# A change to a kernel

A Trainium2 kernel in raw Bass. Each change is traced through the code before it is run; then its result is given, and at the end why.

## The inputs

From the reference program:

~~~python
kernel_name = 'mk_adaln_d1_jaxref_r8_a8bb87'
~~~

The reference program's inputs, by name, type and shape:

~~~text
L0_attn_hidden_states: float32 [8, 512, 128]
L0_attn_in_proj_w: float32 [512, 128]
L0_attn_conv_w: float32 [256, 1, 4]
L0_attn_conv_b: float32 [256]
L0_attn_x_proj_w: float32 [40, 256]
L0_attn_dt_w: float32 [256, 8]
L0_attn_dt_b: float32 [256]
L0_attn_A_log: float32 [256, 16]
L0_attn_D: float32 [256]
L0_attn_out_proj_w: float32 [128, 256]
L0_ffn_router_w: float32 [128, 8]
L0_ffn_router_b: float32 [8]
L0_ffn_sw1: float32 [128, 256]
L0_ffn_sb1: float32 [256]
L0_ffn_sw2: float32 [256, 128]
L0_ffn_sb2: float32 [128]
L0_ffn_rw1: float32 [8, 128, 256]
L0_ffn_rb1: float32 [8, 256]
L0_ffn_rw2: float32 [8, 256, 128]
L0_ffn_rb2: float32 [8, 128]
L0_c: float32 [8, 128]
L0_wmod: float32 [128, 768]
~~~

## The kernel

This version passes the check below. Parts that the changes do not touch are left out, as marked.

~~~python
from contextlib import ExitStack
import concourse.bass as bass
from concourse import mybir
F32 = mybir.dt.float32
F32R = mybir.dt.float32r
ALU = mybir.AluOpType
ACT = mybir.ActivationFunctionType
AX = mybir.AxisListType
B, L, DM = 8, 512, 128
DI = 2 * DM
NS = 16
R = 8
KC = 4
E, H = 8, 256
P = 128
NT = L // P
Q = DI // P
HQ = H // P
NG = 4
NC = NS // NG
CH = NC * Q
M_UP = (E + 1) * HQ
GROUPS = 2
EG = E // GROUPS
DOWNS = GROUPS * NT
UN = 2 * CH
NU = NG // 2
EPS = 1e-5
GATE_MIN = 0.25
STATE_RING = 4
DECAY_RING = 8
AHEAD = 6
BC_RING = 2
MIX_AT = {8: (0,), 9: (1,), 10: (2,), 11: (3, 4), 12: (5,), 13: (6, 7)}
ROW_RB1, ROW_SB1, ROW_CONVB, ROW_DTB, ROW_D, ROWS = 0, 16, 18, 20, 22, 24
SA, CA, GA, SB, CB, GB = range(6)
class Batch:
    def __init__(self, index, parity):
        self.i = index
        self.p = parity
def adaln_mamba_moe_kernel(nc, x, in_proj_w, conv_w, conv_b, x_proj_w, dt_w, dt_b, a_log, d_skip,
                           out_proj_w, router_w, router_b, sw1, sb1, sw2, sb2, rw1, rb1, rw2, rb2,
                           cond, wmod, out):
    bc_dram = nc.dram_tensor("bc_rows", [B, 2 * NS, L], F32).ap()
    with ExitStack() as ctx:
        def sb(name, shape, dtype=F32):
            return ctx.enter_context(nc.sbuf_tensor(name, shape, dtype))
        def sem(name):
            return ctx.enter_context(nc.semaphore(name))
        ident = sb("ident", [P, P])
        conv_in_wT = sb("conv_in_wT", [P, Q, KC, P])
        z_wT = sb("z_wT", [P, DI])
        xp_wT = sb("xp_wT", [P, Q, 2 * NS + R])
        small_w = sb("small_w", [P, Q * P])
        out_wT = sb("out_wT", [P, Q, DM])
        router_sb = sb("router_sb", [P, E])
        router_bias = sb("router_bias", [P, E])
        up_hi = sb("up_hi", [P, E + 1, H], F32R)
        up_lo = sb("up_lo", [P, E + 1, H], F32R)
        down_w = sb("down_w", [P, E + 1, HQ, DM])
# ... lines 61 to 63 left out
        gateT = sb("gateT", [P, 2, B])
# ... lines 65 to 67 left out
        before = sb("before", [P, E, E], mybir.dt.bfloat16)
# ... lines 69 to 76 left out
        state = sb("state", [P, STATE_RING, NU, L])
        bc = sb("bc", [P, BC_RING, 2, NG, L])
        gT_mix = sb("gT_mix", [P, NT * DI])
        g_soft = sb("g_soft", [P, Q, L])
        x1 = sb("x1", [P, NT, DM])
        h2 = sb("h2", [P, L])
        h2_hi = sb("h2_hi", [P, L], F32R)
        h2_lo = sb("h2_lo", [P, L], F32R)
        h1 = sb("h1", [P, M_UP, L])
        w9 = sb("w9", [P, NT, E + 1])
        out_sb = sb("out_sb", [P, NT, DM])
        table_scratch = sb("table_scratch", [P, 4])
        bn = sb("bn", [P, NT, 6])
        mean_var = sb("mean_var", [P, 2, NT, 2])
        rstd = sb("rstd", [P, 2, NT])
        router_stats = sb("router_stats", [P, 2 * NT + 1])
        rmax, rsum = router_stats[:, 0:NT], router_stats[:, NT:2 * NT]
        pace = router_stats[:, 2 * NT:2 * NT + 1]
        gT = gT_mix[:, :].rearrange("p (t c) -> p t c", t=NT)
        mix = gT_mix[:, :].rearrange("p (g e d) -> p g e d", g=2, e=EG)
        gt_eq = gT_mix[:, 0:2 * NT * E * E].rearrange("p (g t e j) -> p g t e j", g=2, t=NT, e=E)
        lg, ex, pr, rank = (gT_mix[:, k * NT * E:(k + 1) * NT * E].rearrange("p (t e) -> p t e", t=NT)
                            for k in range(2 * E, 2 * E + 4))
        xhat2 = out_sb
        turned = h2
        bcdt = rows[0:2 * NS + R, :]
        w9T = rows[64:64 + E + 1, :]
        dt_wT = small_w[0:2 * NS + R, :].rearrange("p (q d) -> p q d", q=Q)
        down_bias = small_w[64:64 + E + 1, 0:DM]
        raw = h1[:, :, :].rearrange("p m t -> p (m t)")
        in_raw = raw[:, 0:4 * DM].rearrange("p (j d) -> p j d", j=4)
        conv_raw = raw[:, 512:512 + Q * KC].rearrange("p (q k) -> p q k", q=Q)
        conv_in_raw = raw[:, 1024:2048].rearrange("p (q k d) -> p q k d", q=Q, k=KC)
        xp_raw = raw[0:2 * NS + R, 2048:2048 + DI]
        dt_raw = raw[:, 2560:2560 + Q * (2 * NS + R)].rearrange("p (q r) -> p q r", q=Q)
        out_raw = raw[:, 3072:3072 + DI]
        vec_raw = raw[0:ROWS, 3584:3584 + P]
# ... lines 114 to 118 left out
        psum = ctx.enter_context(nc.psum_tensor("psum", [P, 8, 512], F32))
        Y = (psum[:, 0, :], psum[:, 1, :])
        IN = psum[:, 2:4, :]
        A = (psum[:, 4, :], psum[:, 5, :])
        OUTP = psum[:, 6, :]
        G_ROWS = psum[:, 6:8, :].rearrange("p a c -> p (a c)")
        MISC = psum[:, 7, :]
        MOD = psum[:, 6, 0:6 * B]
        cond_in = sem("condition_in")
        vec_in = sem("vectors_in")
        taps_in = sem("convolution_in")
        proj_in = sem("projections_in")
        experts_in = sem("experts_in")
        x_in = sem("x_in")
        x1_in = sem("residual_in")
        bc_stored = sem("bc_stored")
        b_in = [sem(f"b_in{i}") for i in range(BC_RING)]
        c_in = [sem(f"c_in{i}") for i in range(BC_RING)]
        out_stored = sem("out_stored")
        const_made = sem("const_made")
        raw_ready = sem("conv_scaled")
        set_mm = sem("setup_matmul")
        set_ev = sem("setup_evacuated")
        cond_silu = sem("cond_silu")
        gate_steps = sem("gate_steps")
        a_exp = sem("a_exp")
        bn_done = sem("bn_done")
        stats_done = sem("stats_done")
        rstd_eps = sem("rstd_eps")
        rstd_done = sem("rstd_done")
        xhat_done = sem("xhat_done")
        xT_done = sem("xT_done")
# ... lines 151 to 168 left out
        scan_done = sem("scan_done")
        read_done = sem("readout_done")
# ... lines 171 to 180 left out
        stats2_done = sem("stats2_done")
        rstd2_eps = sem("rstd2_eps")
        rstd2_done = sem("rstd2_done")
# ... lines 184 to 194 left out
        w9_done = sem("weights_done")
        w9T_mm = sem("weights_transposed")
        w9T_done = sem("weightsT_done")
        up_done = sem("up_done")
        gelu_done = sem("gelu_done")
        down_done = sem("down_done")
        shared_done = sem("shared_done")
# ... lines 202 to 205 left out
        out_done = sem("out_done")
# ... lines 207 to 209 left out
        block = ctx.enter_context(nc.Block())
        def z_bank(n, half):
            return Y[half] if n.i == 0 else A[half]
        def skip_rows(b):
            return gT_mix[:, :].rearrange("p (q t) -> p q t", q=Q) if b.i == 0 else skip
        def units_after(b, u):
            return b.i * UN + (u + 1)
        def unit(u):
            return u // (2 * Q), (u // 2) % Q, NU * (u % 2)
        CONSTS = 8
        EXPERT_LOADS = 8 * 16
        MM_COND, MM_MOD, MM_TAPS, MM_PROJ, MM_VEC = range(1, 6)
        EV_MOD, EV_TAPS, EV_PROJ, EV_VEC = range(1, 5)
        def mixed_after(a, j):
            return mixmul_done, DOWNS * a.i + j + 1
        UP_RING = (A[0], A[1], OUTP)
        def is_last(b):
            return isinstance(b.i, int) and b.i == B - 1
        def residual_tile(b):
            return x_sb[:, :, :] if is_last(b) else x1[:, :, :]
        def pipeline(eng, slots, setup=None):
            slots(None, None, None, Batch(0, 0))
            if setup:
                setup()
            slots(None, None, Batch(0, 0), Batch(1, 1))
            for i in range(B + 1):
                slots(*(Batch(k, k % 2) if 0 <= k < B else None for k in (i, i - 1, i + 1, i + 2)))
        @block.sync
        def _(sp):
            first = [
                (taps_in, in_raw, in_proj_w.rearrange("(j p) d -> p j d", p=P)),
                (taps_in, conv_raw, conv_w.rearrange("(q p) o k -> p q (o k)", p=P)),
                (proj_in, xp_raw[0:2 * NS, :], x_proj_w[R:R + 2 * NS, :]),
                (proj_in, xp_raw[2 * NS:2 * NS + R, :], x_proj_w[0:R, :]),
                (proj_in, out_raw, out_proj_w),
            ]
            experts = [
                (router_sb[:, :], router_w),
                (router_bias[:, :], router_b.partition_broadcast(P)),
                (up_raw[:, 0:E, :], rw1.rearrange("e d h -> d e h")),
# ... lines 250 to 254 left out
            ]
            sp.dma_start(x_sb[:, :, :], x[0].rearrange("(t p) d -> p t d", p=P)).then_inc(x_in, 16)
            for arrived, dst, src in first:
                sp.dma_start(dst, src).then_inc(arrived, 16)
            sp.wait_ge(const_made, CONSTS)
            sp.dma_start(dt_raw[:, :, 2 * NS:2 * NS + R],
                         dt_w.rearrange("(q p) r -> p q r", p=P)).then_inc(proj_in, 16)
            for dst, src in experts:
                sp.dma_start(dst, src).then_inc(experts_in, 16)
            def load_bc(b, pair):
                slot = pair % BC_RING
                for which, arrived in enumerate((b_in[slot], c_in[slot])):
                    if not (isinstance(b.i, int) and b.i * NC + pair < BC_RING):
                        sp.wait_ge(read_done if which else input_done,
                                   units_after(b, 2 * Q * (pair - BC_RING) + 2 * Q - 1))
                    src = bc_dram[b.i, which * NS + pair * NG:which * NS + (pair + 1) * NG, :]
                    sp.dma_start(bc[:, slot, which, :, :].rearrange("p n t -> p (n t)"),
                                 src.rearrange("n t -> (n t)").partition_broadcast(P)
                                 ).then_inc(arrived, 16)
            def load_x(m):
                sp.dma_start(x_sb[:, :, :], x[m.i].rearrange("(t p) d -> p t d", p=P)
                             ).then_inc(x_in, 16)
            def load_residual(b):
                sp.dma_start(residual_tile(b), x[b.i].rearrange("(t p) d -> p t d", p=P)
                             ).then_inc(x1_in, 16)
            def slots(b, a, n, m):
                first_batch = n and isinstance(n.i, int) and n.i == 0
                if m and first_batch:
                    sp.wait_ge(xT_done, m.i)
                    load_x(m)
                if n:
                    sp.wait_ge(bcdt_done, n.i + 1)
                    sp.dma_start(bc_dram[n.i], bcdt[0:2 * NS, :]).then_inc(bc_stored, 16)
                    sp.wait_ge(bc_stored, n.i * 16 + 16)
                if m and n and not first_batch:
                    load_x(m)
                if b:
                    load_bc(b, 2)
                    load_bc(b, 3)
                if n:
                    load_bc(n, 0)
                if b and is_last(b):
                    sp.wait_ge(xT_done, B)
                    load_residual(b)
                if a:
                    sp.wait_ge(out_done, a.i + 1)
                    sp.dma_start(out[a.i].rearrange("(t p) d -> p t d", p=P),
                                 out_sb[:, :, :]).then_inc(out_stored, 16)
                if b and not is_last(b):
                    load_residual(b)
                if n:
                    load_bc(n, 1)
            pipeline(sp, slots)
            sp.wait_ge(out_stored, 16 * B)
        @block.gpsimd
        def _(pool):
            pool.memset(ident[:, :], 0.0).then_inc(const_made, 1)
            pool.memset(before[:, :, :], 1.0).then_inc(const_made, 1)
            pool.memset(minus_half, -0.5).then_inc(const_made, 1)
            pool.memset(eps_tile, EPS).then_inc(const_made, 1)
            pool.memset(dt_raw, 0.0).then_inc(const_made, 1)
            pool.memset(w9[:, :, :], 1.0).then_inc(const_made, 1)
            pool.wait_ge(const_made, 6)
            pool.affine_select(out=ident[:, :], in_=ident[:, :], pattern=[[-1, P]],
                               compare_op=ALU.not_equal, fill=1.0, base=0,
                               channel_multiplier=1).then_inc(const_made, 1)
            pool.affine_select(out=before[:, :, :], in_=before[:, :, :], pattern=[[1, E], [-1, E]],
                               compare_op=ALU.is_gt, fill=0.0, base=0,
                               channel_multiplier=0).then_inc(const_made, 1)
            def make_rstd(which, stats, eps_added, done, b):
                pool.wait_ge(stats, b.i + 1)
                pool.tensor_tensor(rstd[:, which, :], mean_var[:, which, :, 1], eps_tile,
                                   ALU.add).then_inc(eps_added, 1)
                pool.wait_ge(eps_added, b.i + 1)
                pool.tensor_tensor(rstd[:, which, :], rstd[:, which, :], minus_half,
                                   ALU.pow).then_inc(done, 1)
            def readout(b, u, paced=True):
                pair, q, first = unit(u)
                if u % (2 * Q) == 0:
                    pool.wait_ge(c_in[pair % BC_RING], b.i * 32 + 16 * (pair // BC_RING + 1))
                if paced:
                    pool.wait_ge(input_done, units_after(b, u + 1))
                pool.wait_ge(scan_done, units_after(b, u))
                pool.tensor_tensor(state[:, u % STATE_RING, :, :], state[:, u % STATE_RING, :, :],
                                   bc[:, pair % BC_RING, 1, first:first + NU, :],
                                   ALU.mult).then_inc(read_done, 1)
            def slots(b, a, n, m):
                if a:
                    readout(a, UN - 1, paced=b is not None)
                for u in range(UN - 1):
                    if b:
                        readout(b, u)
                    if a and u == 2:
                        make_rstd(1, stats2_done, rstd2_eps, rstd2_done, a)
                    if m and u == 5:
                        make_rstd(0, stats_done, rstd_eps, rstd_done, m)
            pipeline(pool, slots)
        @block.tensor
        def _(pe):
            pe.wait_ge(const_made, CONSTS)
            pe.wait_ge(cond_in, 32)
            nc.tensor.transpose(psum[:, 2, 0:B], cond_raw, ident[0:B, 0:B]).then_inc(set_mm, 1)
            pe.wait_ge(cond_silu, 1)
            for j, chunk in enumerate((SA, CA, SB, CB, GA, GB)):
                last = nc.tensor.matmul(MOD[:, j * B:(j + 1) * B],
                                        wmod_sb[:, chunk * DM:(chunk + 1) * DM], condT,
                                        start=True, stop=True)
            last.then_inc(set_mm, 1)
            def setup():
                pe.wait_ge(raw_ready, 1)
                for q in range(Q):
                    for k in range(KC):
                        last = nc.tensor.transpose(psum[:, 4 + q, k * P:(k + 1) * P],
                                                   conv_in_raw[:, q, k, :], ident[:, :])
                last.then_inc(set_mm, 1)
                pe.wait_ge(proj_in, 4 * 16)
                for q in range(Q):
                    cols = slice(q * P, (q + 1) * P)
                    nc.tensor.transpose(psum[:, 0, cols], in_raw[:, Q + q, :], ident[:, :])
                    nc.tensor.transpose(psum[:, 0, DI + q * P:DI + (q + 1) * P], out_raw[:, cols],
                                        ident[:, :])
                    nc.tensor.transpose(psum[0:2 * NS + R, 1, cols], dt_raw[:, q, :], ident[:, :])
                    last = nc.tensor.transpose(psum[:, 1, DI + q * 64:DI + q * 64 + 2 * NS + R],
                                               xp_raw[:, cols], ident[0:2 * NS + R, 0:2 * NS + R])
                last.then_inc(set_mm, 1)
                pe.wait_ge(vec_in, 6 * 16)
                nc.tensor.transpose(psum[:, 3, 0:ROWS], vec_raw,
                                    ident[0:ROWS, 0:ROWS]).then_inc(set_mm, 1)
# ... lines 383 to 386 left out
                    pe.wait_ge(zs_done, 2)
                pe.wait_ge(skip_done, Q * b.i + Q)
                for q in range(Q):
                    for t in range(NT):
                        last = nc.tensor.matmul(Y[q][:, t * P:(t + 1) * P],
                                                skip_rows(b)[:, q, t * P:(t + 1) * P],
                                                ident[:, :],
                                                start=(t == 0), stop=False, is_transpose=True,
                                                skip_group_check=True)
                last.then_inc(skip_acc, 1)
            def y_add(b, u):
                _, q, _ = unit(u)
                pe.wait_ge(read_done, units_after(b, u))
                for s in range(NU):
                    for t in range(NT):
                        last = nc.tensor.matmul(Y[q][:, t * P:(t + 1) * P],
                                                state[:, u % STATE_RING, s, t * P:(t + 1) * P],
                                                ident[:, :], start=False,
                                                stop=(u in (UN - 3, UN - 1) and s == NU - 1),
                                                is_transpose=True, skip_group_check=True)
                last.then_inc(yacc_done, 1)
            def x_transpose(m, n, a):
                pe.wait_ge(xhat_done, m.i + 1)
                if a:
                    pe.wait_ge(w9T_done, a.i + 1)
                elif n:
                    pe.wait_ge(bcdt_done, n.i + 1)
# ... lines 414 to 416 left out
            def conv_in(n, q):
                if q == 0:
# ... lines 419 to 421 left out
                    if not (isinstance(n.i, int) and n.i < 3):
                        pe.wait_ge(mixmul_done, DOWNS * (n.i - 2))
                    elif n.i == 2:
                        pe.wait_ge(zs_done, 2 * n.i)
# ... lines 426 to 451 left out
            def dt_proj(n, q):
                pe.wait_ge(bcdt_done, n.i + 1)
                nc.tensor.matmul(A[q], dt_wT[2 * NS:2 * NS + R, q, :],
                                 bcdt[2 * NS:2 * NS + R, :], start=True,
                                 stop=True).then_inc(dt_done, 1)
            def g_transpose(a, n):
                pe.wait_ge(gT_done, a.i + 1)
                if not (isinstance(a.i, int) and a.i == 0):
                    pe.wait_ge(out_done, a.i)
                if n:
                    pe.wait_ge(bcdt_done, n.i + 1)
                else:
                    pe.wait_ge(w9T_done, a.i)
                for q in range(Q):
                    for t in range(NT):
                        last = nc.tensor.transpose(G_ROWS[:, q * L + t * P:q * L + (t + 1) * P],
                                                   gT[:, t, q * P:(q + 1) * P], ident[:, :])
                last.then_inc(g_tr, 1)
            def out_proj(a):
                pe.wait_ge(g_done, a.i + 1)
                for q in range(Q):
                    last = nc.tensor.matmul(OUTP, out_wT[:, q, :], g_soft[:, q, :],
                                            start=(q == 0), stop=(q == Q - 1))
                last.then_inc(oproj_done, 1)
            def att_transpose(a):
                pe.wait_ge(att_done, a.i + 1)
                for t in range(NT):
                    last = nc.tensor.transpose(OUTP[:, t * DM:(t + 1) * DM],
                                               turned[:, t * P:(t + 1) * P], ident[:, :])
                last.then_inc(attT_done, 1)
            def keep_busy(a, n, count):
                if n:
                    pe.wait_ge(zs_done, 2 * n.i + 2)
                else:
                    pe.wait_ge(mixmul_done, DOWNS * a.i)
                for k in range(count):
                    nc.tensor.transpose(A[1][:, 0:P], ident[:, :], ident[:, :])
            def x1_transpose(a):
                pe.wait_ge(xhat2_done, a.i + 1)
                for t in range(NT):
                    last = nc.tensor.transpose(MISC[:, t * P:(t + 1) * P], xhat2[:, t, :], ident[:, :])
                last.then_inc(x1T_done, 1)
            def router(a):
                if isinstance(a.i, int) and a.i == 0:
                    pe.wait_ge(experts_in, EXPERT_LOADS)
                pe.wait_ge(h2_high, a.i + 1)
                for t in range(NT):
                    last = nc.tensor.matmul(MISC[:, t * E:(t + 1) * E], h2[:, t * P:(t + 1) * P],
                                            router_sb[:, :], start=True, stop=True)
                last.then_inc(router_mm, 1)
            def up(a, n, m):
                bank = UP_RING[m % 3]
                if m == 0:
                    if isinstance(a.i, int) and a.i == 0:
                        pe.wait_ge(up_split, 1)
                    pe.wait_ge(h2_split, a.i + 1)
                if m >= 3:
                    pe.wait_ge(gelu_done, M_UP * a.i + m - 2)
                elif m == 2:
                    pe.wait_ge(x1_done, a.i + 1)
                elif n:
                    pe.wait_ge(zs_done, 2 * n.i + m + 1)
                else:
                    pe.wait_ge(mixmul_done, DOWNS * a.i)
                cols = slice((m % HQ) * P, (m % HQ + 1) * P)
                high, low = up_hi[:, m // HQ, cols], up_lo[:, m // HQ, cols]
                nc.tensor.matmul(bank, high, h2_hi[:, :], start=True, stop=False)
                nc.tensor.matmul(bank, high, h2_lo[:, :], start=False, stop=False)
                nc.tensor.matmul(bank, low, h2_hi[:, :], start=False,
                                 stop=True).then_inc(up_done, 1)
            def weights_transpose(a):
                pe.wait_ge(w9_done, a.i + 1)
                pe.wait_ge(lg_step, 3 * a.i + 1)
                for t in range(NT):
                    last = nc.tensor.transpose(MISC[0:E + 1, t * P:(t + 1) * P], w9[:, t, :],
                                               ident[:, :])
                last.then_inc(w9T_mm, 1)
# ... lines 529 to 559 left out
            def acc_transpose(a):
                pe.wait_ge(acc_done, a.i + 1)
                for t in range(NT):
                    last = nc.tensor.transpose(OUTP[:, t * DM:(t + 1) * DM],
                                               turned[:, t * P:(t + 1) * P], ident[:, :])
                last.then_inc(accT_done, 1)
# ... lines 566 to 630 left out
                for u in range(8, UN - 2):
                    for j in MIX_AT[u]:
                        if a and j + 2 < DOWNS:
                            down(a, j + 2)
                        if a:
                            mix_add(a, j)
                    if m and u == 10:
                        x_transpose(m, n, a)
                    if b and u < UN - 3:
                        y_add(b, u - 1)
                if a:
                    acc_transpose(a)
            pipeline(pe, slots, setup)
        @block.scalar
        def _(act):
            loads = [
                (cond_in, cond_raw, cond),
                (cond_in, wmod_sb, wmod),
                (vec_in, vec_raw[ROW_RB1:ROW_SB1, :], rb1.rearrange("e (q p) -> (e q) p", p=P)),
                (vec_in, vec_raw[ROW_SB1:ROW_CONVB, :], sb1.rearrange("(q p) -> q p", p=P)),
                (vec_in, vec_raw[ROW_CONVB:ROW_DTB, :], conv_b.rearrange("(q p) -> q p", p=P)),
                (vec_in, vec_raw[ROW_DTB:ROW_D, :], dt_b.rearrange("(q p) -> q p", p=P)),
                (vec_in, vec_raw[ROW_D:ROWS, :], d_skip.rearrange("(q p) -> q p", p=P)),
                (vec_in, a_raw, a_log.rearrange("(q p) n -> p q n", p=P)),
            ]
# ... lines 656 to 658 left out
            nc.scalar.activation(condT, psum[:, 2, 0:B], ACT.Silu).then_inc(cond_silu, 1)
            def setup():
                act.wait_ge(vec_in, 6 * 16)
                nc.scalar.activation(a_neg[:, :, :], a_raw, ACT.Exp).then_inc(a_exp, 1)
            def load_silu_table(n):
                if not (isinstance(n.i, int) and n.i == 0):
                    act.wait_ge(silu_table, n.i)
                nc.scalar.activation(table_scratch[:, 0:1], eps_tile[:, 0:1],
                                     ACT.Silu).then_inc(silu_table, 1)
            def load_gelu_table(a):
                if not (isinstance(a.i, int) and a.i == 0):
                    act.wait_ge(gelu_table, a.i)
                nc.scalar.activation(table_scratch[:, 2:3], eps_tile[:, 0:1],
                                     ACT.Gelu).then_inc(gelu_table, 1)
            def load_exp_table(a):
                if not (isinstance(a.i, int) and a.i == 0):
                    act.wait_ge(exp_table, a.i)
                nc.scalar.activation(table_scratch[:, 1:2], eps_tile[:, 0:1],
                                     ACT.Exp).then_inc(exp_table, 1)
            def decays(b, u):
                pair, q, first = unit(u)
                r = u % DECAY_RING
                if u == 0:
                    act.wait_ge(delta_done, Q * b.i + Q)
                if not (isinstance(b.i, int) and b.i == 0 and u < DECAY_RING):
                    act.wait_ge(scan_done, units_after(b, u - DECAY_RING))
                for s in range(NU):
                    k = pair * NG + first + s
                    last = nc.scalar.activation(decay[:, r, s, 1:L], delta[:, b.p, q, 1:L], ACT.Exp,
                                                scale=a_neg[:, q, k:k + 1])
                last.then_inc(decay_done[b.p], 1)
# ... lines 690 to 698 left out
            def x_silu(n, q):
                if q == 0 and not (isinstance(n.i, int) and n.i < 2):
                    act.wait_ge(input_done, (n.i - 1) * UN)
                if q == 0 and n.i == 0:
                    act.wait_ge(set_ev, EV_VEC)
# ... lines 704 to 749 left out
            def g_rows(a, n):
                act.wait_ge(g_tr, a.i + 1)
                act.wait_ge(delta_done, Q * a.i + 2 * Q if n or isinstance(a.i, int) and a.i < B - 1
                            else Q * B)
                nc.scalar.activation(g_soft[:, :, :].rearrange("p q t -> p (q t)"), G_ROWS,
                                     ACT.Copy).then_inc(g_done, 1)
            def att_rows(a):
                act.wait_ge(oproj_done, a.i + 1)
                nc.scalar.activation(turned[:, :], OUTP, ACT.Copy,
                                     scale=gateT[:, 0, bass.ds(a.i, 1)]).then_inc(att_done, 1)
# ... lines 760 to 775 left out
            def h2_rows(a):
                act.wait_ge(x1T_done, a.i + 1)
                nc.scalar.activation(h2[:, :], MISC, ACT.Identity, scale=modT[:, 3, bass.ds(a.i, 1)],
                                     bias=modT[:, 2, bass.ds(a.i, 1)]).then_inc(h2_done, 1)
                nc.scalar.activation(h2_hi[:, :], MISC, ACT.Identity,
                                     scale=modT[:, 3, bass.ds(a.i, 1)],
                                     bias=modT[:, 2, bass.ds(a.i, 1)]).then_inc(h2_high, 1)
            def router_e(a):
                act.wait_ge(lg_step, 3 * a.i + 3)
                nc.scalar.activation(ex[:, :, :], lg[:, :, :], ACT.Exp).then_inc(router_exp, 1)
            def weights_out(a):
                act.wait_ge(w9T_mm, a.i + 1)
                if not (isinstance(a.i, int) and a.i == 0):
                    act.wait_ge(shared_done, a.i)
                nc.scalar.activation(w9T[:, :], MISC[0:E + 1, :], ACT.Copy).then_inc(w9T_done, 1)
            def gelu(a, m):
                act.wait_ge(up_done, M_UP * a.i + m + 1)
                if m == 0 and not (isinstance(a.i, int) and a.i == 0):
                    act.wait_ge(down_done, DOWNS * a.i)
                bias = ROW_RB1 + m
                nc.scalar.activation(h1[:, m, :], UP_RING[m % 3], ACT.Gelu,
                                     bias=vec[:, bias:bias + 1]).then_inc(gelu_done, 1)
            def slots(b, a, n, m):
                if n:
                    load_silu_table(n)
# ... lines 801 to 846 left out
                    if m and j == 6 and m.i != 1:
                        h_rows(m)
                    if a:
                        mix_scaled(a, j)
                if n:
                    decays(n, 2)
                if a:
                    mix_scaled(a, DOWNS - 1)
                    acc_rows(a)
                if n:
                    for u in range(3, AHEAD):
                        decays(n, u)
            pipeline(act, slots, setup)
        @block.vector
        def _(dve):
            nc.vector.memset(h_sb[:, 0:KC - 1], 0.0)
            nc.vector.memset(decay[:, :, :, 0:1], 0.0)
            def setup():
                dve.wait_ge(taps_in, 2 * 16)
                for q in range(Q):
                    for k in range(KC):
                        last = nc.vector.tensor_scalar(conv_in_raw[:, q, k, :], in_raw[:, q, :],
                                                       conv_raw[:, q, k:k + 1], None, ALU.mult)
                last.then_inc(raw_ready, 1)
                dve.wait_ge(set_mm, MM_MOD)
                for j in range(4):
                    last = nc.vector.tensor_scalar(modT[:, j, :], MOD[:, j * B:(j + 1) * B],
                                                   float(j % 2), None, ALU.add)
                last.then_inc(set_ev, 1)
                raw_gates = MOD[:, 4 * B:6 * B].rearrange("p (g b) -> p g b", g=2)
                nc.vector.tensor_scalar(gate_sign[:, :, :], raw_gates, 0.0, 2.0, ALU.is_ge,
                                        ALU.mult).then_inc(gate_steps, 1)
                nc.vector.tensor_scalar(gateT[:, :, :], raw_gates, -1.0, GATE_MIN, ALU.mult,
                                        ALU.max).then_inc(gate_steps, 1)
                dve.wait_ge(gate_steps, 2)
                nc.vector.tensor_tensor(gateT[:, :, :], gateT[:, :, :], raw_gates,
                                        ALU.max).then_inc(gate_steps, 1)
                dve.wait_ge(gate_steps, 3)
                nc.vector.scalar_tensor_tensor(out=gateT[:, :, :], in0=gate_sign[:, :, :],
                                               scalar=-1.0, in1=gateT[:, :, :], op0=ALU.add,
                                               op1=ALU.mult).then_inc(gate_steps, 1)
                dve.wait_ge(set_mm, MM_TAPS)
                for q in range(Q):
                    last = nc.vector.tensor_copy(
                        conv_in_wT[:, q, :, :].rearrange("p k c -> p (k c)"), psum[:, 4 + q, :])
                last.then_inc(set_ev, 1)
                dve.wait_ge(set_mm, MM_PROJ)
                nc.vector.tensor_copy(z_wT[:, :], psum[:, 0, 0:DI])
                nc.vector.tensor_copy(out_wT[:, :, :].rearrange("p q d -> p (q d)"),
                                      psum[:, 0, DI:2 * DI])
                nc.vector.tensor_copy(small_w[0:2 * NS + R, :], psum[0:2 * NS + R, 1, 0:DI])
                for q in range(Q):
                    last = nc.vector.tensor_copy(xp_wT[:, q, :],
                                                 psum[:, 1, DI + q * 64:DI + q * 64 + 2 * NS + R])
                last.then_inc(set_ev, 1)
                dve.wait_ge(set_mm, MM_VEC)
                nc.vector.tensor_copy(vec[:, :], psum[:, 3, 0:ROWS]).then_inc(set_ev, 1)
                dve.wait_ge(a_exp, 1)
                nc.vector.tensor_scalar(a_neg[:, :, :], a_neg[:, :, :], -1.0, None, ALU.mult)
# ... lines 906 to 922 left out
            def make_delta(n):
# ... lines 924 to 926 left out
                dve.wait_ge(sp_exp, n.i + 1)
                nc.vector.tensor_tensor(d, d, e, ALU.add).then_inc(delta_step, 1)
                dve.wait_ge(delta_step, 3 * n.i + 1)
                dve.wait_ge(sp_ln, n.i + 1)
# ... lines 931 to 938 left out
            def delta_x(n):
                dve.wait_ge(delta_done, Q * n.i + Q)
                dve.wait_ge(xproj_done, n.i + 1)
                dve.wait_ge(skip_done, Q * n.i + Q)
                nc.vector.tensor_tensor(du[:, n.p, :, :], du[:, n.p, :, :], delta[:, n.p, :, :],
                                        ALU.mult).then_inc(du_done, 1)
# ... lines 945 to 955 left out
            def scan(b, u):
                dve.wait_ge(decay_done[b.p], (b.i // 2) * UN + u + 1)
                if not (isinstance(b.i, int) and b.i == 0 and u < STATE_RING):
                    dve.wait_ge(yacc_done, units_after(b, u - STATE_RING))
                dve.wait_ge(input_done, units_after(b, u))
                nc.vector.tensor_tensor_scan(
                    state[:, u % STATE_RING, :, :].rearrange("p n t -> p (n t)"),
                    decay[:, u % DECAY_RING, :, :].rearrange("p n t -> p (n t)"),
                    IN.rearrange("p n t -> p (n t)"), 0.0, ALU.mult, ALU.add).then_inc(scan_done, 1)
            def gate_y(a):
                dve.wait_ge(yacc_done, units_after(a, UN - 1))
                dve.wait_ge(zs_done, 2 * a.i + 2)
                if not (isinstance(a.i, int) and a.i == 0):
                    dve.wait_ge(mixT_done, DOWNS * a.i)
                nc.vector.tensor_tensor(
                    gT.rearrange("p t (q c) -> p q t c", q=Q),
                    psum[:, 0:2, :].rearrange("p q (t c) -> p q t c", t=NT),
                    z_silu[:, a.p, :, :].rearrange("p t (q c) -> p q t c", q=Q),
                    ALU.mult).then_inc(gT_done, 1)
            def residual(a):
                x1_tile = residual_tile(a)
                dve.wait_ge(x1_in, 16 * a.i + 16)
                dve.wait_ge(attT_done, a.i + 1)
                nc.vector.tensor_tensor(x1_tile, OUTP.rearrange("p (t d) -> p t d", t=NT), x1_tile,
                                        ALU.add).then_inc(x1_done, 1)
                dve.wait_ge(x1_done, a.i + 1)
                for t in range(NT):
                    last = nc.vector.bn_stats(bn[:, t, :], x1_tile[:, t, :])
                last.then_inc(bn2_done, 1)
                dve.wait_ge(bn2_done, a.i + 1)
                nc.vector.memset(pace, 0.0)
                for t in range(NT):
                    last = nc.vector.bn_aggr(mean_var[:, 1, t, :], bn[:, t, :])
                last.then_inc(stats2_done, 1)
            def x1hat(a):
                x1_tile = residual_tile(a)
                dve.wait_ge(rstd2_done, a.i + 1)
                if not (isinstance(a.i, int) and a.i == 0):
                    dve.wait_ge(out_stored, 16 * a.i)
                for t in range(NT):
                    last = nc.vector.tensor_scalar(xhat2[:, t, :], x1_tile[:, t, :],
                                                   mean_var[:, 1, t, 0:1], rstd[:, 1, t:t + 1],
                                                   ALU.subtract, ALU.mult)
                last.then_inc(xhat2_done, 1)
            def logits(a):
                if isinstance(a.i, int) and a.i == 0:
                    dve.wait_ge(experts_in, EXPERT_LOADS)
                dve.wait_ge(router_mm, a.i + 1)
                dve.wait_ge(g_tr, a.i + 1)
                nc.vector.tensor_tensor(lg[:, :, :], MISC[:, 0:NT * E].rearrange("p (t e) -> p t e", t=NT),
                                        router_bias[:, :].unsqueeze(1).broadcast_to([P, NT, E]),
                                        ALU.add).then_inc(lg_step, 1)
                dve.wait_ge(lg_step, 3 * a.i + 1)
                nc.vector.tensor_reduce(rmax, lg[:, :, :], AX.X, ALU.max).then_inc(lg_step, 1)
                dve.wait_ge(lg_step, 3 * a.i + 2)
                nc.vector.tensor_tensor(lg[:, :, :], lg[:, :, :],
                                        rmax.unsqueeze(2).broadcast_to([P, NT, E]),
                                        ALU.subtract).then_inc(lg_step, 1)
            def top2(a):
                k = 8 * a.i
                dve.wait_ge(router_exp, a.i + 1)
                nc.vector.tensor_reduce(rsum, ex[:, :, :], AX.X, ALU.add).then_inc(prob_step, 1)
                dve.wait_ge(prob_step, k + 1)
                nc.vector.reciprocal(rmax, rsum).then_inc(prob_step, 1)
                dve.wait_ge(prob_step, k + 2)
                nc.vector.tensor_tensor(pr[:, :, :], ex[:, :, :],
                                        rmax.unsqueeze(2).broadcast_to([P, NT, E]),
                                        ALU.mult).then_inc(prob_step, 1)
                dve.wait_ge(prob_step, k + 3)
                mine = pr[:, :, :].unsqueeze(3).broadcast_to([P, NT, E, E])
                other = pr[:, :, :].unsqueeze(2).broadcast_to([P, NT, E, E])
                nc.vector.tensor_tensor(gt_eq[:, 1, :, :, :], other, mine, ALU.is_equal
                                        ).then_inc(prob_step, 1)
                nc.vector.tensor_tensor(gt_eq[:, 0, :, :, :], other, mine, ALU.is_gt
                                        ).then_inc(prob_step, 1)
                dve.wait_ge(prob_step, k + 5)
                nc.vector.tensor_tensor(
                    gt_eq[:, 1, :, :, :], gt_eq[:, 1, :, :, :],
                    before[:, :, :].unsqueeze(1).broadcast_to([P, NT, E, E]),
                    ALU.mult).then_inc(prob_step, 1)
                dve.wait_ge(prob_step, k + 6)
                nc.vector.tensor_tensor(gt_eq[:, 0, :, :, :], gt_eq[:, 0, :, :, :],
                                        gt_eq[:, 1, :, :, :], ALU.add).then_inc(prob_step, 1)
                dve.wait_ge(prob_step, k + 7)
                nc.vector.tensor_reduce(rank[:, :, :], gt_eq[:, 0, :, :, :], AX.X,
                                        ALU.add).then_inc(prob_step, 1)
                dve.wait_ge(prob_step, k + 8)
                nc.vector.scalar_tensor_tensor(out=w9[:, :, 0:E], in0=rank[:, :, :], scalar=1.5,
                                               in1=pr[:, :, :], op0=ALU.is_lt,
                                               op1=ALU.mult).then_inc(w9_done, 1)
            def split_up_weights():
# ... lines 1047 to 1049 left out
                nc.vector.tensor_tensor(up_lo[:, :, :], up_raw, up_hi[:, :, :].bitcast(F32),
                                        ALU.subtract).then_inc(up_split, 1)
            def split_h2(a):
                dve.wait_ge(h2_high, a.i + 1)
                if not (isinstance(a.i, int) and a.i == 0):
                    dve.wait_ge(up_done, M_UP * a.i)
                nc.vector.tensor_tensor(h2_lo[:, :], h2[:, :], h2_hi[:, :].bitcast(F32),
                                        ALU.subtract).then_inc(h2_split, 1)
            def finish(a):
                dve.wait_ge(accT_done, a.i + 1)
                nc.vector.tensor_tensor(out_sb[:, :, :], OUTP.rearrange("p (t d) -> p t d", t=NT),
                                        residual_tile(a), ALU.add).then_inc(out_done, 1)
            def slots(b, a, n, m):
                if b:
                    scan_input(b, 0)
                    scan(b, 0)
                    scan_input(b, 1)
                if a:
                    gate_y(a)
                if b:
                    scan(b, 1)
                    scan_input(b, 2)
                    scan(b, 2)
                if b:
                    scan_input(b, 3)
                if a:
                    residual(a)
                if b:
                    scan(b, 3)
                if a:
                    x1hat(a)
                if b:
                    scan_input(b, 4)
                    scan(b, 4)
                if a:
                    split_h2(a)
                    logits(a)
                if b:
                    scan_input(b, 5)
                    scan(b, 5)
                if a:
                    top2(a)
                if b:
                    scan_input(b, 6)
                if m:
                    stats(m)
                if b:
                    scan(b, 6)
                if m:
                    xhat(m)
                if n and n.i == 0:
                    split_up_weights()
                if b:
                    scan_input(b, 7)
                    scan(b, 7)
                if n:
                    make_delta(n)
                for u in range(8, UN):
                    if b:
                        scan_input(b, u)
                    if a:
                        if u == UN - 1:
                            finish(a)
                    if b:
                        scan(b, u)
                    if n and u == 12:
                        delta_x(n)
            pipeline(dve, slots, setup)
_INS = ["L0_attn_hidden_states", "L0_attn_in_proj_w", "L0_attn_conv_w", "L0_attn_conv_b",
        "L0_attn_x_proj_w", "L0_attn_dt_w", "L0_attn_dt_b", "L0_attn_A_log", "L0_attn_D",
        "L0_attn_out_proj_w", "L0_ffn_router_w", "L0_ffn_router_b", "L0_ffn_sw1", "L0_ffn_sb1",
        "L0_ffn_sw2", "L0_ffn_sb2", "L0_ffn_rw1", "L0_ffn_rb1", "L0_ffn_rw2", "L0_ffn_rb2",
        "L0_c", "L0_wmod"]
_OUTS = [((B, L, DM), "float32")]
def kernel(**inputs):
    import numpy as _np
    import concourse.bacc as _bacc
    from concourse import mybir as _mybir
    from concourse.bass_utils import run_bass_kernel_spmd as _run
    nc = _bacc.Bacc("TRN2", target_bir_lowering=False, num_devices=1)
    arrays, args = {}, []
    for name in _INS:
        a = _np.ascontiguousarray(inputs[name])
        arrays[f"in_{name}_dram"] = a
        args.append(nc.dram_tensor(f"in_{name}_dram", a.shape, _mybir.dt.from_np(a.dtype),
                                   kind="ExternalInput").ap())
    for i, (shape, dtype) in enumerate(_OUTS):
        dt = _mybir.dt.from_np(_np.dtype(dtype))
        args.append(nc.dram_tensor(f"out_{i}_dram", shape, dt, kind="ExternalOutput").ap())
# ... lines 1139 to 1142 left out
~~~

## The check

Each version is built for the chip and then run in the instruction-level simulator with its race detector on. The run must end, and the outputs must be finite and agree with the reference within bounds. A version can fail by a data race, a semaphore race, a deadlock, NaN or inf, wrong values, a read of memory that it has not written, or a refusal by the build. The simulator fills memory that was never written with NaN and refuses most reads of bytes that still belong to an earlier tile.

## Change 1, to the kernel above

~~~diff
--- before.py
+++ after.py
@@ -42,6 +42,7 @@
                            out_proj_w, router_w, router_b, sw1, sb1, sw2, sb2, rw1, rb1, rw2, rb2,
                            cond, wmod, out):
     bc_dram = nc.dram_tensor("bc_rows", [B, 2 * NS, L], F32).ap()
+    gate_dram = nc.dram_tensor("gate_row", [DM, 1], F32).ap()
     with ExitStack() as ctx:
         def sb(name, shape, dtype=F32):
             return ctx.enter_context(nc.sbuf_tensor(name, shape, dtype))
@@ -89,6 +90,7 @@
         bn = sb("bn", [P, NT, 6])
         mean_var = sb("mean_var", [P, 2, NT, 2])
         rstd = sb("rstd", [P, 2, NT])
+        gate_row = sb("gate_row_sb", [P, DM])
         router_stats = sb("router_stats", [P, 2 * NT + 1])
         rmax, rsum = router_stats[:, 0:NT], router_stats[:, NT:2 * NT]
         pace = router_stats[:, 2 * NT:2 * NT + 1]
@@ -98,6 +100,7 @@
         lg, ex, pr, rank = (gT_mix[:, k * NT * E:(k + 1) * NT * E].rearrange("p (t e) -> p t e", t=NT)
                             for k in range(2 * E, 2 * E + 4))
         xhat2 = out_sb
+        total = gT_mix[:, 0:NT * DM].rearrange("p (t d) -> p t d", t=NT)
         turned = h2
         bcdt = rows[0:2 * NS + R, :]
         w9T = rows[64:64 + E + 1, :]
@@ -135,6 +138,10 @@
         b_in = [sem(f"b_in{i}") for i in range(BC_RING)]
         c_in = [sem(f"c_in{i}") for i in range(BC_RING)]
         out_stored = sem("out_stored")
+        gate_stored = sem("gate_stored")
+        gate_in = sem("gate_in")
+        sum_step = sem("tail_sum_steps")
+        end_step = sem("tail_end_steps")
         const_made = sem("const_made")
         raw_ready = sem("conv_scaled")
         set_mm = sem("setup_matmul")
@@ -227,13 +234,14 @@
             return isinstance(b.i, int) and b.i == B - 1
         def residual_tile(b):
             return x_sb[:, :, :] if is_last(b) else x1[:, :, :]
-        def pipeline(eng, slots, setup=None):
+        def pipeline(eng, slots, tail, setup=None):
             slots(None, None, None, Batch(0, 0))
             if setup:
                 setup()
             slots(None, None, Batch(0, 0), Batch(1, 1))
-            for i in range(B + 1):
+            for i in range(B):
                 slots(*(Batch(k, k % 2) if 0 <= k < B else None for k in (i, i - 1, i + 1, i + 2)))
+            tail(Batch(B - 1, (B - 1) % 2))
         @block.sync
         def _(sp):
             first = [
@@ -304,8 +312,20 @@
                     load_residual(b)
                 if n:
                     load_bc(n, 1)
-            pipeline(sp, slots)
-            sp.wait_ge(out_stored, 16 * B)
+                if b and b.i == 1:
+                    sp.wait_ge(gate_steps, 4)
+                    sp.dma_start(gate_dram, gateT[:, 1, B - 1:B]).then_inc(gate_stored, 16)
+                    sp.wait_ge(gate_stored, 16)
+                    sp.dma_start(gate_row[:, :], gate_dram.rearrange("d a -> (d a)"
+                                                                     ).partition_broadcast(P)
+                                 ).then_inc(gate_in, 16)
+            def tail(a):
+                for t in range(NT):
+                    sp.wait_ge(out_done, a.i + t + 1)
+                    sp.dma_start(out[a.i, t * P:(t + 1) * P, :],
+                                 out_sb[:, t, :]).then_inc(out_stored, 16)
+            pipeline(sp, slots, tail)
+            sp.wait_ge(out_stored, 16 * (B - 1) + 16 * NT)
         @block.gpsimd
         def _(pool):
             pool.memset(ident[:, :], 0.0).then_inc(const_made, 1)
@@ -348,7 +368,9 @@
                         make_rstd(1, stats2_done, rstd2_eps, rstd2_done, a)
                     if m and u == 5:
                         make_rstd(0, stats_done, rstd_eps, rstd_done, m)
-            pipeline(pool, slots)
+            def tail(a):
+                make_rstd(1, stats2_done, rstd2_eps, rstd2_done, a)
+            pipeline(pool, slots, tail)
         @block.tensor
         def _(pe):
             pe.wait_ge(const_made, CONSTS)
@@ -640,7 +662,63 @@
                         y_add(b, u - 1)
                 if a:
                     acc_transpose(a)
-            pipeline(pe, slots, setup)
+            def shared_tiles(a):
+                pe.wait_ge(gelu_done, M_UP * a.i + M_UP)
+                for t in range(NT):
+                    for q in range(HQ):
+                        nc.tensor.matmul(OUTP[:, t * DM:(t + 1) * DM],
+                                         h1[:, E * HQ + q, t * P:(t + 1) * P],
+                                         down_w[:, E, q, :], start=(q == 0), stop=False,
+                                         skip_group_check=True)
+            def bias_tiles(a):
+                pe.wait_ge(w9T_done, a.i + 1)
+                for t in range(NT):
+                    last = nc.tensor.matmul(OUTP[:, t * DM:(t + 1) * DM],
+                                            w9T[:, t * P:(t + 1) * P], down_bias[:, :],
+                                            start=False, stop=True, skip_group_check=True)
+                last.then_inc(shared_done, 1)
+            def down_tile(a, j):
+                t, group = j // GROUPS, j % GROUPS
+                if j < 2:
+                    pe.wait_ge(gelu_done, M_UP * a.i + M_UP - 2 + j)
+                else:
+                    pe.wait_ge(sum_step, EG * (j - 1))
+                for e in range(EG):
+                    for q in range(HQ):
+                        last = nc.tensor.matmul(A[j % 2][:, e * DM:(e + 1) * DM],
+                                                h1[:, (group * EG + e) * HQ + q,
+                                                   t * P:(t + 1) * P],
+                                                down_w[:, group * EG + e, q, :],
+                                                start=(q == 0), stop=(q == HQ - 1))
+                last.then_inc(down_done, 1)
+            def tail(a):
+                for u in range(UN - 4, UN - 1):
+                    y_add(a, u)
+                keep_busy(a, None, 8)
+                y_add(a, UN - 1)
+                keep_busy(a, None, 10)
+                g_transpose(a, None)
+                keep_busy(a, None, 8)
+                out_proj(a)
+                keep_busy(a, None, 5)
+                att_transpose(a)
+                keep_busy(a, None, 36)
+                x1_transpose(a)
+                keep_busy(a, None, 10)
+                up(a, None, 0)
+                up(a, None, 1)
+                router(a)
+                for m in range(2, M_UP):
+                    up(a, None, m)
+                shared_tiles(a)
+                down_tile(a, 0)
+                down_tile(a, 1)
+                weights_transpose(a)
+                down_tile(a, 2)
+                bias_tiles(a)
+                for j in range(3, DOWNS):
+                    down_tile(a, j)
+            pipeline(pe, slots, tail, setup)
         @block.scalar
         def _(act):
             loads = [
@@ -856,7 +934,17 @@
                 if n:
                     for u in range(3, AHEAD):
                         decays(n, u)
-            pipeline(act, slots, setup)
+            def tail(a):
+                g_rows(a, None)
+                att_rows(a)
+                load_gelu_table(a)
+                h2_rows(a)
+                for k in range(M_UP):
+                    gelu(a, k)
+                load_exp_table(a)
+                router_e(a)
+                weights_out(a)
+            pipeline(act, slots, tail, setup)
         @block.vector
         def _(dve):
             nc.vector.memset(h_sb[:, 0:KC - 1], 0.0)
@@ -1114,7 +1202,56 @@
                         scan(b, u)
                     if n and u == 12:
                         delta_x(n)
-            pipeline(dve, slots, setup)
+            def last_readout(b):
+                pair, q, first = unit(UN - 1)
+                dve.wait_ge(c_in[pair % BC_RING], b.i * 32 + 16 * (pair // BC_RING + 1))
+                dve.wait_ge(scan_done, units_after(b, UN - 1))
+                nc.vector.tensor_tensor(state[:, (UN - 1) % STATE_RING, :, :],
+                                        state[:, (UN - 1) % STATE_RING, :, :],
+                                        bc[:, pair % BC_RING, 1, first:first + NU, :],
+                                        ALU.mult).then_inc(read_done, 1)
+            def sum_block(a, j):
+                t, group = j // GROUPS, j % GROUPS
+                if j == 0:
+                    dve.wait_ge(w9_done, a.i + 1)
+                dve.wait_ge(down_done, DOWNS * a.i + j + 1)
+                for e in range(EG):
+                    block = A[j % 2][:, e * DM:(e + 1) * DM]
+                    weight = w9[:, t, group * EG + e:group * EG + e + 1]
+                    if group == 0 and e == 0:
+                        nc.vector.tensor_scalar(total[:, t, :], block, weight, None,
+                                                ALU.mult).then_inc(sum_step, 1)
+                    else:
+                        dve.wait_ge(sum_step, EG * j + e)
+                        nc.vector.scalar_tensor_tensor(out=total[:, t, :], in0=block,
+                                                       scalar=weight, in1=total[:, t, :],
+                                                       op0=ALU.mult, op1=ALU.add
+                                                       ).then_inc(sum_step, 1)
+            def end_tile(a, t):
+                dve.wait_ge(sum_step, EG * GROUPS * (t + 1))
+                dve.wait_ge(shared_done, a.i + 1)
+                nc.vector.tensor_tensor(total[:, t, :], OUTP[:, t * DM:(t + 1) * DM],
+                                        total[:, t, :], ALU.add).then_inc(end_step, 1)
+                dve.wait_ge(end_step, 2 * t + 1)
+                dve.wait_ge(gate_in, 16)
+                nc.vector.tensor_tensor(total[:, t, :], total[:, t, :], gate_row[:, :],
+                                        ALU.mult).then_inc(end_step, 1)
+                dve.wait_ge(end_step, 2 * t + 2)
+                nc.vector.tensor_tensor(out_sb[:, t, :], total[:, t, :],
+                                        residual_tile(a)[:, t, :], ALU.add).then_inc(out_done, 1)
+            def tail(a):
+                last_readout(a)
+                gate_y(a)
+                residual(a)
+                x1hat(a)
+                split_h2(a)
+                logits(a)
+                top2(a)
+                for j in range(DOWNS):
+                    sum_block(a, j)
+                    if j % GROUPS == GROUPS - 1:
+                        end_tile(a, j // GROUPS)
+            pipeline(dve, slots, tail, setup)
 _INS = ["L0_attn_hidden_states", "L0_attn_in_proj_w", "L0_attn_conv_w", "L0_attn_conv_b",
         "L0_attn_x_proj_w", "L0_attn_dt_w", "L0_attn_dt_b", "L0_attn_A_log", "L0_attn_D",
         "L0_attn_out_proj_w", "L0_ffn_router_w", "L0_ffn_router_b", "L0_ffn_sw1", "L0_ffn_sb1",
~~~

### Trace

1. The hunks in order.
- `gate_dram`, [128,1] in DRAM.
- `gate_row`, [128,128] F32 in SBUF, 512 bytes per partition.
- `total`, a view of `gT_mix` columns 0 to 511.
- Semaphores `gate_stored`, `gate_in`, `sum_step`, `end_step`.
- `pipeline`: the loop runs B trips instead of B+1, then `tail(Batch(7,1))`.
- sync: gate round trip at b.i == 1; the last store becomes four stores; final wait 16*7+64.
- Pool: its tail is only `make_rstd`.
- PE: `shared_tiles`, `bias_tiles`, `down_tile` and a tail over Y (banks 0, 1), OUTP (bank 6), A (banks 4, 5) and MISC (bank 7).
- ACT: a tail without `mix_scaled` and `acc_rows`.
- DVE: `last_readout` (increments `read_done`), `sum_block`, `end_tile`, and a tail.

2. Gate path. SP waits `gate_steps` 4, and the DVE setup gives that fourth increment on the final gateT write. `gateT[:, 1, B - 1:B]` is [128,1], the shape of `gate_dram`. The read back waits `gate_stored` 16, as the Trainium skill on DMA ordering requires (the full count of the first DMA before the dependent one). The broadcast gives gate_row[p,d] = gate[d]. `end_tile` waits `gate_in` 16. Written before read; this closes. The SBUF growth is small and its total cannot be formed.

3. `total` against its aliases. gt_eq is columns 0 to 511; lg, ex, pr and rank begin at 512. The last gt_eq read is the rank reduce; `top2` waits k+8 before `w9_done`, and `sum_block(7,0)` waits `w9_done` 8. PE's read of gT ends at `g_tr`, which `logits` waits for. Batch 6's mix readers are covered by `mixT_done` 56 in `gate_y`. No conflict here.

4. `down_tile` and `sum_block` with a.i = 7. Trips j=0 and j=1 need gelu_done 142 and 143; `shared_tiles` has already waited 144 on the PE queue. For j=2, `sum_step` 4 means block 0 is consumed, so A[0] is free; for j=7, `sum_step` 24 means block 5 is consumed, freeing A[1]. DVE waits down_done 57 to 64. Each e opens and ends its q group before the next start, so later bit clears touch only finished data. After each tile's first step, the chain on `total` waits EG*j+e each time. The order is sound.

5. Can the tail deadlock? ACT does 18 gelus, then `router_e`, which needs lg_step 24 from `logits`; DVE `top2` gives w9_done 8; PE's `weights_transpose` gives w9T_mm; `weights_out` needs shared_done 7, the seven earlier batches on these counts. `down_tile(2)` needs sum block 0, which needs only w9_done and down_done 57. Then `bias_tiles` needs w9T_done 8. The stores wait out_done 8 to 11, and `end_tile` gives exactly those. No cycle appears in the printed lines.

6. The last readout. Before, Pool did every one: `readout(a, UN - 1, paced=b is not None)`. Now, for batch 7, Pool does units 0 to 14 in `slots`, and DVE does unit 15 through `last_readout`, with `.then_inc(read_done, 1)` on the same semaphore. UN = 16. Units 14 and 15 should bring `read_done` to 127 and 128. Question: can DVE's increment arrive before Pool's for unit 14?

7. Pool's `readout(b,14)` waits input_done for unit 15 (128) and scan_done for unit 14 (127), so it cannot start until `scan_input(15)` is done. After `scan_input(15)`, DVE has `finish(6)` (waits accT_done 7), `scan(15)` (decay_done, yacc_done for unit 11, input_done), then `last_readout` (c_in for pair 3, scan_done 128). yacc for unit 11 implies only readouts through 11. c_in for pair 3 rests on SP's wait for readout unit 7. accT_done comes from `acc_transpose`, queued on PE ahead of tail's y_add(12) onward. None of these waits covers Pool's readout 14. The Trainium skill's overview says engines run in parallel and synchronize only through semaphores, so the two increments are unordered.

8. The consequence on PE. `y_add(a,14)` does `pe.wait_ge(read_done, units_after(b, u))`, which is 7*16+15 = 127. Pool units through 13 give 126; DVE's unit 15 makes it 127 while Pool may still be multiplying slot 14 % 4 = 2. PE would then read state slot 2 under Pool's write. Pool's two-input op is roughly twice as slow as DVE's, so the window is not merely formal, though `finish` and `scan(15)` stand ahead of DVE's step. The wait at 127 can be met by either engine's increment, and nothing closes this. It is a semaphore race, with a data race on state behind it.

9. The data side of `last_readout`: state slot 3 was written by scan 15, waited by scan_done, and bc slot 1 by c_in. The operands are legal for DVE, both in SBUF on partition 0. Only the counter is at fault.

10. OUTP accumulation. `shared_tiles` runs t = 0 to 3, each with `start=(q == 0)` and `stop=False`, into 128-column quarters of bank 6. `bias_tiles` later adds with `start=False`. The Trainium skill's PSUM page says a first matmul clears the written bits over the whole 2 KiB bank in the quadrants written. At t=3, q=0 the bits of t=0, 1 and 2 are cleared, and only columns 384 to 511 are set again. `down_tile` writes other banks in between. The bias matmul for t=0 therefore overwrites the shared sum; the same holds for t=1 and t=2, and only t=3 accumulates. Three quarters of batch 7's rows lose the shared expert: finite, wrong values on every schedule.

11. Remaining places. `keep_busy(a, None, …)` waits mixmul_done 56, after which batch 6's mixing has left A. `up` m=2 waits x1_done 8, after DVE has read OUTP. `x1hat` waits out_stored 112 before rewriting out_sb. `weights_out` reads MISC after w9T_mm. `end_tile` reads OUTP after shared_done 8, and PE writes only A by then. These hold. The left-out body of `scan_input` cannot order unit 14's readout, since that starts after `scan_input(15)`.

12. Two faults stand. The lost shared sums in step 10 are certain, but only comparison with the reference shows them. The unordered increments of `read_done` come earlier, at the tail's first y_adds, and the missing order follows from the waits themselves on any schedule, so the race detector should meet them during the run. The forecast is a semaphore race on `read_done` first, with wrong values as the runner-up.

Verdict before the run: it fails with a semaphore race (chance of passing: 3 in 100).

### Result

The version failed with a semaphore race.

~~~text
SemaphoreRace: DVE (I-7222) increments semaphore 150:readout_done from 127 to 128 and is not ordered after PE (I-3969)'s wait for it >= 125, which can be met by Pool (I-739) (incremented it to 125) and also by this update: on hardware the wait may pass after either.
~~~

## Trying a fix

Steps 7 and 8 found this `read_done` fault. PE's wait for 125 is `y_add(a, 12)`; DVE's 127 to 128 is `last_readout`, which must follow Pool's 127 increments. A wait there supplies that. Step 10's lost sums need one bank-clearing `start` in `shared_tiles`.

~~~diff
--- before.py
+++ after.py
@@ -669,5 +669,6 @@
                         nc.tensor.matmul(OUTP[:, t * DM:(t + 1) * DM],
                                          h1[:, E * HQ + q, t * P:(t + 1) * P],
-                                         down_w[:, E, q, :], start=(q == 0), stop=False,
+                                         down_w[:, E, q, :], start=(t == 0 and q == 0),
+                                         stop=False,
                                          skip_group_check=True)
             def bias_tiles(a):
@@ -1207,4 +1208,5 @@
                 dve.wait_ge(c_in[pair % BC_RING], b.i * 32 + 16 * (pair // BC_RING + 1))
                 dve.wait_ge(scan_done, units_after(b, UN - 1))
+                dve.wait_ge(read_done, units_after(b, UN - 2))
                 nc.vector.tensor_tensor(state[:, (UN - 1) % STATE_RING, :, :],
                                         state[:, (UN - 1) % STATE_RING, :, :],
~~~

The new wait for 127 puts DVE's increment after every increment that `y_add` counts at 125, 126 and 127. Pool's unit 14 needs only `input_done` and `scan_done` values already given, so no cycle forms. One clearing start leaves the first write of each later quarter to overwrite, and the bias then adds. The remaining risk is a tail hazard that rests on left-out lines and was hidden by the early stop. Chance of passing: 88 in 100.

The patched version passed the check.

The run confirms that both hunks together pass; no chip ran the patched version, and neither hunk was tested alone. The added wait cures the race, giving up any overlap of DVE's last multiply with Pool's unit 14. That DVE's increment "must follow Pool's 127 increments" is too strong: order after PE's waits would do too, as would a semaphore of its own in `last_readout` and the last `y_add`.

## Why change 1 failed

By the race detector's rule, an increment that a wait did not count, and that could also meet it in place of one it counted, is safe only when ordered after the wait or after the increments it counted. Before the change Pool alone incremented `read_done`, so its queue order protected every `y_add`.

A chip could be harmed: engines synchronize only through semaphores (the Trainium skill's overview), so PE could transpose a `state` slot that Pool has not finished multiplying. That depends on timing.

The trace in hindsight. Steps 6 to 8 decided it, finding the second incrementer of `read_done` and the missing order. They worked the wait at 127 (unit 14); the message names 125 (unit 12), and by the same code 125, 126 and 127 are all exposed.

Step 11's remark that mixing "has left A" rests on the body of `mix_scaled`, and step 5's `shared_done` 7 on the lines that increment it in the earlier batches, both left out.

Step 10's second fault did not show, because the run stopped at the race. By the PSUM page it stands on a chip: each later `start` clears the bank's bits before `bias_tiles` adds. The patched version lacks it: only the first matmul of `shared_tiles` clears the bank. No run had that fault without the race, so its effect on the outputs was not shown.

To carry over. When one step of a counted chain moves to another engine, check whether its increment still goes to the shared semaphore, and test every remaining wait on it that does not count the new increment but could also be met by it in place of one it counts, not only the last: either that wait, or the increments that it counts, must be ordered before the new increment.
